# Transformer layer: cross-attention, self-attention, GELU MLP and block-quantised feed-forward

A Trainium2 kernel in raw Bass, and a series of changes to it. Each change is traced through the code, then its result is given.

The kernel runs its phases over 16 batches of 128 rows and passes data between them through internal DRAM tensors. In cross_phase the pool splits each context chunk into a high and a low part, and the tensor engine projects keys and values through `proj` with `split_matmul`. The same engine computes scores twice: once in `top`, so that the vector engine can take the maxima, and once in `score`, for the scalar engine's exponentials. While batch i is weighed into `acc` and the pool adds up its exponentials for the denominators, the keys, values and maxima of batch i + 1 are prepared in the same macro. Each engine has its own instruction stream. Counting semaphores that start at `START`, with waits written as a batch offset plus an index, order the reuse of `scores`, `proj`, `v_t`, `probsT` and `total`.

## The inputs

The reference program's inputs, by name, type and shape:

~~~text
x: float32 [16, 128, 512]
ctx_1024: float32 [16, 2048, 512]
L0_xattn_wq: float32 [512, 512]
L0_xattn_bq: float32 [512]
L0_xattn_wk: float32 [512, 512]
L0_xattn_bk: float32 [512]
L0_xattn_wv: float32 [512, 512]
L0_xattn_bv: float32 [512]
L0_xattn_wo: float32 [512, 512]
L0_xattn_bo: float32 [512]
L0_attn_ln1_scale: float32 [512]
L0_attn_ln1_bias: float32 [512]
L0_attn_wq: float32 [512, 16, 32]
L0_attn_wk: float32 [512, 16, 32]
L0_attn_wv: float32 [512, 16, 32]
L0_attn_wo: float32 [16, 32, 512]
L0_attn_ln2_scale: float32 [512]
L0_attn_ln2_bias: float32 [512]
L0_attn_w1: float32 [512, 2048]
L0_attn_b1: float32 [2048]
L0_attn_w2: float32 [2048, 512]
L0_attn_b2: float32 [512]
L0_ffn_w_gate: float32 [1408, 512]
L0_ffn_w_up: float32 [1408, 512]
L0_ffn_w_down: float32 [512, 1408]
~~~

## The kernel

This version passes the check below. Parts that the changes do not touch are left out, as marked.

~~~python
import numpy as np
import concourse.bass as bass
from concourse import mybir
from contextlib import ExitStack
F32 = mybir.dt.float32
F32R = mybir.dt.float32r
ACT = mybir.ActivationFunctionType
ALU = mybir.AluOpType
AX = mybir.AxisListType
P = 128
B, S, D = 16, 128, 512
KEYS = 2048
NH, DH = 16, 32
DC = D // P
HG = P // DH
KC = 512
NKC = KEYS // KC
KT = KEYS // P
TPC = KC // P
MT = 4
START = 1
CUTS = ((0, 0), (0, 1), (1, 0))
class Scope:
# ... lines 24 to 26 left out
    def sb(self, name, shape, dtype=F32):
        return self.stack.enter_context(self.nc.sbuf_tensor(f"{self.tag}_{name}", shape, dtype))
    def ps(self, name, shape):
        return self.stack.enter_context(self.nc.psum_tensor(f"{self.tag}_{name}", shape, F32))
    def sem(self, name):
        self.sems.append(self.nc.alloc_semaphore(f"{self.tag}_{name}"))
        return self.sems[-1]
    def block(self):
        with self.nc.Block() as first:
            @first.gpsimd
            def _(pool):
                for sem in self.sems:
                    pool.sem_inc(sem, START)
        return self.stack.enter_context(self.nc.Block())
def looped(nc, eng, start, end):
    return nc.Fori(start, end, engines=[eng.engine], hint_back_edge=True)
def split_matmul(pe, out, lhs, rhs, first=True, last=True):
    for n, (a, b) in enumerate(CUTS):
        mm = pe.matmul(out, lhs[a], rhs[b], start=first and n == 0, stop=last and n == 2)
    return mm
NORM_LINKS = 6
def norm_stats(dve, src, st, eps, chain, before, var_ready):
    dve.bn_stats(st[:, 0:6], src).then_inc(chain, 1)
    dve.wait_ge(chain, before + 1)
    halves = st[:, 0:6].rearrange("p (e k) -> p k e", e=2)
    dve.tensor_reduce(st[:, 6:8], halves[:, 1:3], AX.X, ALU.add).then_inc(chain, 1)
    dve.tensor_tensor(st[:, 10:11], st[:, 1:2], st[:, 4:5], ALU.subtract).then_inc(chain, 1)
    dve.wait_ge(chain, before + 3)
    dve.tensor_scalar(st[:, 8:9], st[:, 6:7], 0.5, None, ALU.mult).then_inc(chain, 1)
    dve.tensor_scalar(st[:, 7:8], st[:, 7:8], 1.0 / D, eps, ALU.mult, ALU.add).then_inc(chain, 1)
    dve.tensor_scalar(st[:, 10:11], st[:, 10:11], st[:, 10:11], 0.25, ALU.mult, ALU.mult).then_inc(chain, 1)
    dve.wait_ge(chain, before + 6)
    dve.tensor_tensor(st[:, 9:10], st[:, 7:8], st[:, 10:11], ALU.add).then_inc(var_ready, 1)
def q_phase(nc, x, wq, bq, ident, q_all):
    scale = float(DH) ** -0.5
    with ExitStack() as stack:
# ... lines 63 to 86 left out
        NM = B // MT
        block = sc.block()
        @block.sync
        def _(sp):
            def load_x(m):
                for j in range(MT):
                    sp.dma_start(x_t[:, j], x_v[m][:, j]).then_inc(x_loaded[j], 16)
            def store_q(m):
                for g in range(DC):
                    sp.wait_ge(q_ready, START + m * DC + (g + 1))
                    sp.dma_start(q_v[m][g], q_out[:, g % 2]).then_inc(stored[g % 2], 16)
            load_x(0)
            sp.dma_start(w_raw[:], wq).then_inc(loaded, 16)
            sp.dma_start(b_t[:], bq).then_inc(loaded, 16)
            sp.dma_start(id_t[:], ident).then_inc(loaded, 16)
            with looped(nc, sp, 0, NM - 1) as m:
                sp.wait_ge(y_ready, START + m * MT + MT)
                load_x(m + 1)
                store_q(m)
            store_q(NM - 1)
            for k in range(2):
                sp.wait_ge(stored[k], START + 16 * NM * DC // 2)
        @block.gpsimd
        def _(pool):
            pool.memset(half[:], -0.5).then_inc(half_set, 1)
            pool.wait_ge(half_set, START + 1)
            with looped(nc, pool, 0, NM) as m:
                pool.wait_ge(var_ready, START + m * MT + MT)
                pool.tensor_tensor(rstd[:], st[:, :, 9], half[:], ALU.pow).then_inc(rstd_ready, 1)
        @block.scalar
        def _(act):
            act.wait_ge(loaded, START + 48)
            for c in range(DC):
                act.activation(w[0][:, c], w_raw[:, c], ACT.Copy).then_inc(w_hi, 1)
            act.mul(bs_t[:], b_t[:], scale).then_inc(bias_ready, 1)
            act.wait_ge(bias_ready, START + 1)
            with looped(nc, act, 0, NM) as m:
                for j in range(MT):
                    act.wait_ge(turned, START + m * MT + (j + 1))
                    act.activation(yT[0][:, :, j * S:(j + 1) * S],
                                   tr[:, j].rearrange("p (c s) -> p c s", c=DC), ACT.Copy).then_inc(yT_hi, 1)
                for g in range(DC):
                    act.wait_ge(projected, START + m * DC + (g + 1))
                    if g >= 2:
                        act.wait_ge(stored[g % 2], START + m * 32 + 16)
                    else:
                        act.wait_ge(stored[g % 2], START + m * 32)
                    act.activation(q_out[:, g % 2].rearrange("p j s -> p (j s)"), pr[:, g], ACT.Identity,
                                   bias=bs_t[:, g:g + 1], scale=scale).then_inc(q_ready, 1)
        @block.vector
        def _(dve):
            def stats(m):
                dve.wait_ge(rstd_ready, START + m)
                for j in range(MT):
                    dve.wait_ge(x_loaded[j], START + m * 16 + 16)
                    norm_stats(dve, x_t[:, j], st[:, j], 1e-5, chain, START + m * MT * NORM_LINKS + j * NORM_LINKS,
                               var_ready)
            def normalise(m):
                dve.wait_ge(rstd_ready, START + m + 1)
                dve.wait_ge(turned, START + m * MT)
                for j in range(MT):
                    dve.tensor_scalar(y_t[:, j], x_t[:, j], st[:, j, 8:9], rstd[:, j:j + 1],
                                      ALU.subtract, ALU.mult).then_inc(y_ready, 1)
            def macro(m, last=False):
                for j in range(MT):
                    dve.wait_ge(yT_hi, START + m * MT + (j + 1))
                    hi = yT[0][:, :, j * S:(j + 1) * S]
                    dve.tensor_tensor(yT[1][:, :, j * S:(j + 1) * S], tr[:, j].rearrange("p (c s) -> p c s", c=DC),
                                      hi.bitcast(F32), ALU.subtract).then_inc(yT_ready, 1)
                if not last:
                    stats(m + 1)
                    normalise(m + 1)
            stats(0)
            normalise(0)
            for c in range(DC):
                dve.wait_ge(w_hi, START + c + 1)
                dve.tensor_tensor(w[1][:, c], w_raw[:, c], w[0][:, c].bitcast(F32), ALU.subtract).then_inc(w_ready, 1)
            with looped(nc, dve, 0, NM - 1) as m:
                macro(m)
            macro(NM - 1, last=True)
        @block.tensor
        def _(pe):
            pe.wait_ge(loaded, START + 48)
            with looped(nc, pe, 0, NM) as m:
                for j in range(MT):
                    pe.wait_ge(y_ready, START + m * MT + (j + 1))
                    pe.wait_ge(yT_ready, START + m * MT)
                    for c in range(DC):
                        t = pe.transpose(tr[:, j, c * P:(c + 1) * P], y_t[:, j, c * P:(c + 1) * P], id_t[:])
                    t.then_inc(turned, 1)
                pe.wait_ge(yT_ready, START + m * MT + MT)
                pe.wait_ge(w_ready, START + DC)
                pe.wait_ge(q_ready, START + m * DC)
                for g in range(DC):
                    for c in range(DC):
                        mm = split_matmul(pe, pr[:, g], [k[:, c, g * P:(g + 1) * P] for k in w],
                                          [k[:, c] for k in yT], c == 0, c == DC - 1)
                    mm.then_inc(projected, 1)
def await_count(eng, sem, value):
    if not isinstance(value, int) or value > 0:
        eng.wait_ge(sem, START + value)
def cross_phase(nc, ctx, wk, bk, wv, bv, ident, q_all, attT):
    NS = NKC * DC
    ADDS = NS - DC
# ... lines 191 to 197 left out
    with ExitStack() as stack:
# ... lines 199 to 234 left out
        turned, shift_ready = sc.sem("turned"), sc.sem("shift_ready")
        scored, exped, pv_done = sc.sem("scored"), sc.sem("exped"), sc.sem("pv_done")
        paired, summed, added, den_done = sc.sem("paired"), sc.sem("summed"), sc.sem("added"), sc.sem("den_done")
        recip_ready, normed, out_ready, stored = (
            sc.sem("recip_ready"), sc.sem("normed"), sc.sem("out_ready"), sc.sem("stored"))
        def rows(j):
            return slice(j * DH, (j + 1) * DH)
        def cols(n, m):
            return slice(n * m, (n + 1) * m)
        block = sc.block()
        @block.sync
        def _(sp):
            def load_ctx(n, c):
                await_count(sp, ctx_ready, n * NKC + c)
                sp.dma_start(ctx_raw[:], ctx[n][c]).then_inc(ctx_loaded, 16)
            def load_q_max(n):
                await_count(sp, m_done, n * NS)
                sp.dma_start(q_max[:], q_all[n].rearrange("g p s -> p g s")).then_inc(q_max_loaded, 16)
            def load_q(i):
                await_count(sp, scored, i * NS)
                sp.dma_start(q_t[:], q_all[i].rearrange("g p s -> p g s")).then_inc(q_loaded, 16)
            def store(i):
                sp.wait_ge(out_ready, START + (i + 1))
                sp.dma_start(attT[i], out_t[:]).then_inc(stored, 16)
            def macro(i, ahead=True):
                load_ctx(i + 1, 1)
                load_q_max(i + 1)
                load_ctx(i + 1, 2)
                load_ctx(i + 1, 3)
                if ahead:
                    load_ctx(i + 2, 0)
                load_q(i + 1)
                store(i)
            sp.dma_start(probsT[:, 0].rearrange("p j t s -> p (j t s)"), wk.rearrange("p c n -> p (c n)")).then_inc(loaded, 16)
            load_ctx(0, 0)
            load_q_max(0)
# ... lines 271 to 280 left out
        def _(pool):
            def split_ctx(n, c):
                pool.wait_ge(ctx_loaded, START + (n * NKC + c + 1) * 16)
                await_count(pool, v_done, n * KT + (c - 1) * TPC)
                pool.tensor_tensor(ctx_t[0][:, c % 2], ctx_raw[:], one[:].to_broadcast([P, DC, KC]),
                                   ALU.mult).then_inc(ctx_hi, 1)
                pool.wait_ge(ctx_hi, START + n * NKC + (c + 1))
                pool.tensor_tensor(ctx_t[1][:, c % 2], ctx_raw[:], ctx_t[0][:, c % 2].bitcast(F32),
                                   ALU.subtract).then_inc(ctx_ready, 1)
            def add_up(i, s):
                pool.wait_ge(exped, START + i * NS + (s + 1))
                pool.wait_ge(summed, START + i * NS + s)
                pool.tensor_tensor(pairs[:], probsT[:, s % 2, :, 0:2], probsT[:, s % 2, :, 2:4], ALU.add).then_inc(paired, 1)
                pool.wait_ge(paired, START + i * NS + (s + 1))
                if s < DC:
                    pool.wait_ge(den_done, START + i)
                    pool.tensor_tensor(total[:, s], pairs[:, :, 0], pairs[:, :, 1], ALU.add).then_inc(summed, 1)
                else:
                    pool.wait_ge(added, START + i * ADDS + (s - DC))
                    pool.tensor_tensor(part[:], pairs[:, :, 0], pairs[:, :, 1], ALU.add).then_inc(summed, 1)
                    pool.wait_ge(summed, START + i * NS + (s + 1))
                    pool.tensor_tensor(total[:, s % DC], total[:, s % DC], part[:], ALU.add).then_inc(added, 1)
            def add_bias(i):
                pool.wait_ge(normed, START + (i + 1))
                pool.wait_ge(stored, START + i * 16)
                pool.tensor_tensor(out_t[:].rearrange("p (g s) -> p g s", g=DC),
                                   recip[:].rearrange("p (g s) -> p g s", g=DC),
                                   bv_t[:].rearrange("p (g o) -> p g o", o=1).to_broadcast([P, DC, S]),
                                   ALU.add).then_inc(out_ready, 1)
            def macro(i, own=True, ahead=True):
                for s in range(NS):
                    add_up(i, s)
                    if own and s in (1, 5, 9):
                        split_ctx(i + 1, (s + 3) // 4)
                    if ahead and s == 13:
                        split_ctx(i + 2, 0)
                add_bias(i)
            pool.memset(one[:], 1.0).then_inc(set_up, 1)
            pool.memset(ones[:], 1.0).then_inc(set_up, 1)
            pool.memset(shift_in[:], 0.0).then_inc(set_up, 1)
            pool.wait_ge(set_up, START + 3)
            for c in range(NKC):
                split_ctx(0, c)
            split_ctx(1, 0)
            pool.wait_ge(loaded, START + 16 * 5)
            with looped(nc, pool, 0, B - 2) as i:
                macro(i)
            macro(B - 2, ahead=False)
            macro(B - 1, own=False, ahead=False)
        @block.scalar
        def _(act):
            def item(n, kind, c, t):
                if kind == "k":
                    act.wait_ge(k_done, START + n * NS + (c * DC + t + 1))
                    act.activation(k_t[:, t, cols(c, KC)], proj[:, t % 2], ACT.Identity,
                                   bias=bk_t[:, t:t + 1]).then_inc(k_ready, 1)
                else:
                    act.wait_ge(v_done, START + n * KT + (c * TPC + t + 1))
                    act.activation(v_t[:, c * TPC + t, :], proj[:, t % 2], ACT.Copy).then_inc(v_ready, 1)
            def exp(i, s):
                act.wait_ge(scored, START + i * NS + (s + 1))
                act.wait_ge(pv_done, START + i * NS + max(s - 1, 0))
                act.wait_ge(paired, START + i * NS + max(s - 1, 0))
                act.activation(probsT[:, s % 2].rearrange("p j t s -> p (j t s)"),
                               scores[:].rearrange("p j n -> p (j n)"), ACT.Exp).then_inc(exped, 1)
            def copy_shift(n):
                act.wait_ge(turned, START + (n + 1))
                act.activation(shift[:], scores[:, 0, 0:S], ACT.Copy).then_inc(shift_ready, 1)
            def macro(i, own=True):
                for s in range(NS):
                    exp(i, s)
                    if own:
                        for it in items(s):
                            item(i + 1, *it)
                if own:
                    for v in range(TPC):
                        item(i + 1, "v", NKC - 1, v)
                    copy_shift(i + 1)
            act.dma_start(total[:].rearrange("p g j s -> p (g j s)"), wv.rearrange("p c n -> p (c n)")).then_inc(loaded, 16)
            act.dma_start(bk_t[:], bk).then_inc(loaded, 16)
            act.dma_start(bv_t[:], bv).then_inc(loaded, 16)
            act.dma_start(id_t[:], ident).then_inc(loaded, 16)
            act.wait_ge(loaded, START + 16 * 5)
            for raw, w in ((probsT[:, 0].rearrange("p j t s -> p (j t s)"), wk_t), (total[:].rearrange("p g j s -> p (g j s)"), wv_t)):
                act.activation(w[0][:].rearrange("p c n -> p (c n)"), raw, ACT.Copy).then_inc(w_hi, 1)
            act.wait_ge(w_ready, START + 2)
            for c in range(NKC):
                for g in range(DC):
                    item(0, "k", c, g)
                for v in range(TPC):
                    item(0, "v", c, v)
            copy_shift(0)
            with looped(nc, act, 0, B - 1) as i:
                macro(i)
            macro(B - 1, own=False)
        @block.vector
        def _(dve):
            def maximum(n, m):
                c, g = divmod(m, DC)
                dve.wait_ge(m_done, START + n * NS + (m + 1))
                dve.tensor_reduce(maxima[:, c, cols(g, HG)], scores[:], AX.X, ALU.max).then_inc(maxed, 1)
            def negate(n):
                dve.wait_ge(maxed, START + n * NS + NS)
                dve.tensor_reduce(neg_max[:], maxima[:].rearrange("p c h -> p h c"), AX.X, ALU.max,
                                  negate=True).then_inc(negated, 1)
                dve.wait_ge(negated, START + (n + 1))
                await_count(dve, turned, n)
                by_row = neg_max[:].rearrange("p (g j) -> p j g", g=DC)
                slots = shift_in[:].rearrange("p (j r) -> p j r", r=DH)
                dve.tensor_copy(slots[:, :, 0:2 * DC:2].bitcast(F32R), by_row).then_inc(shift_cols, 1)
                dve.wait_ge(shift_cols, START + 2 * n + 1)
                dve.tensor_tensor(slots[:, :, 1:2 * DC:2], by_row, slots[:, :, 0:2 * DC:2],
                                  ALU.subtract).then_inc(shift_cols, 1)
            def normalise(i):
                dve.wait_ge(den_done, START + (i + 1))
                dve.wait_ge(out_ready, START + i)
                dve.reciprocal(recip[:], den[:].rearrange("p g s -> p (g s)")).then_inc(recip_ready, 1)
                dve.wait_ge(recip_ready, START + (i + 1))
                dve.tensor_tensor(recip[:], acc[:].rearrange("p g s -> p (g s)"), recip[:],
                                  ALU.mult).then_inc(normed, 1)
            def macro(i, own=True):
                if own:
                    for m in range(NS):
                        maximum(i + 1, m)
                    negate(i + 1)
                normalise(i)
            for k, (raw, w) in enumerate(((probsT[:, 0].rearrange("p j t s -> p (j t s)"), wk_t),
                                          (total[:].rearrange("p g j s -> p (g j s)"), wv_t))):
                dve.wait_ge(w_hi, START + k + 1)
                dve.tensor_tensor(w[1][:].rearrange("p c n -> p (c n)"), raw,
                                  w[0][:].rearrange("p c n -> p (c n)").bitcast(F32), ALU.subtract).then_inc(w_ready, 1)
            for g in range(DC):
                dve.tensor_reduce(pick_col[:, g:g + 1], id_t[:].rearrange("p (j r) -> p j r", r=DH)[:, :, 2 * g:2 * g + 2],
                                  AX.XY, ALU.add).then_inc(picked, 1)
                dve.wait_ge(picked, START + 2 * g + 1)
                dve.tensor_copy(pick[:, g], pick_col[:, g:g + 1].to_broadcast([P, P])).then_inc(picked, 1)
            dve.wait_ge(set_up, START + 3)
            for c in range(NKC):
                for g in range(DC):
                    maximum(0, c * DC + g)
            negate(0)
            with looped(nc, dve, 0, B - 1) as i:
                macro(i)
            macro(B - 1, own=False)
        @block.tensor
        def _(pe):
            def item(n, kind, c, t):
                if kind == "k":
                    if t == 0:
                        pe.wait_ge(ctx_ready, START + n * NKC + (c + 1))
                    if t >= 2:
                        pe.wait_ge(k_ready, START + n * NS + (c * DC + t - 1))
                    else:
                        await_count(pe, v_ready, n * KT + ((c - 1) * TPC + t + 3))
                    for d in range(DC):
                        mm = split_matmul(pe, proj[:, t % 2], [w[:, d, cols(t, P)] for w in wk_t],
                                          [x[:, c % 2, d] for x in ctx_t], d == 0, d == DC - 1)
                    mm.then_inc(k_done, 1)
                else:
                    if t >= 2:
                        pe.wait_ge(v_ready, START + n * KT + (c * TPC + t - 1))
                    else:
                        pe.wait_ge(k_ready, START + n * NS + (c * DC + t + 3))
                    for d in range(DC):
                        mm = split_matmul(pe, proj[:, t % 2], [x[:, c % 2, d, cols(t, P)] for x in ctx_t],
                                          [w[:, d] for w in wv_t], d == 0, d == DC - 1)
                    mm.then_inc(v_done, 1)
            def top(n, m):
                c, g = divmod(m, DC)
                pe.wait_ge(k_ready, START + n * NS + (m + 1))
                if m == 0:
                    pe.wait_ge(q_max_loaded, START + (n + 1) * 16)
                for j in range(HG):
                    mm = pe.matmul(scores[:, j], q_max[rows(j), g], k_t[rows(j), g, cols(c, KC)], start=True, stop=True)
                mm.then_inc(m_done, 1)
            def score(i, s):
# ... lines 457 to 468 left out
                mm.then_inc(scored, 1)
            def weigh(i, s):
                c, g = divmod(s, DC)
                pe.wait_ge(exped, START + i * NS + (s + 1))
                if s == 0:
                    pe.wait_ge(normed, START + i)
                if g == 0:
                    pe.wait_ge(v_ready, START + i * KT + (c + 1) * TPC)
                for t in range(TPC):
                    for j in range(HG):
                        mm = pe.matmul(acc[rows(j), g], v_t[:, c * TPC + t, cols(g * HG + j, DH)], probsT[:, s % 2, j, t],
                                       start=s == 0 and t == 0, stop=s == NS - 1 and t == TPC - 1)
                mm.then_inc(pv_done, 1)
            def denominators(i):
                pe.wait_ge(added, START + (i + 1) * ADDS)
                pe.wait_ge(recip_ready, START + i)
                for j in range(HG):
                    mm = pe.matmul(den[rows(j)], ones[:], total[:, :, j], start=True, stop=True)
                mm.then_inc(den_done, 1)
            def turn(n):
                pe.wait_ge(shift_cols, START + 2 * n + 2)
                pe.transpose(scores[:, 0, 0:P], shift_in[:], id_t[:]).then_inc(turned, 1)
            def macro(i, own=True):
                for s in range(NS):
                    if own and s > DC:
                        pe.wait_ge(maxed, START + (i + 1) * NS + (s - DC))
                    elif s:
                        pe.wait_ge(exped, START + i * NS + s)
                    score(i, s)
                    if s:
                        weigh(i, s - 1)
                    todo = items(s) if own else []
                    for it in todo[:1]:
                        item(i + 1, *it)
                    if own and s >= DC:
                        pe.wait_ge(exped, START + i * NS + (s + 1))
                        top(i + 1, s - DC)
                    for it in todo[1:]:
                        item(i + 1, *it)
                weigh(i, NS - 1)
                if own:
                    for v in range(TPC):
                        m = NS - DC + v
                        pe.wait_ge(maxed, START + (i + 1) * NS + m)
                        top(i + 1, m)
                        item(i + 1, "v", NKC - 1, v)
                    denominators(i)
                    turn(i + 1)
                else:
                    denominators(i)
            pe.wait_ge(w_ready, START + 2)
            pe.wait_ge(picked, START + 2 * DC)
            pe.wait_ge(set_up, START + 3)
            for c in range(NKC):
                for g in range(DC):
                    item(0, "k", c, g)
                for v in range(TPC):
                    item(0, "v", c, v)
                    await_count(pe, maxed, c * DC + v)
                    top(0, c * DC + v)
            turn(0)
            with looped(nc, pe, 0, B - 1) as i:
                macro(i)
            macro(B - 1, own=False)
PRODUCT_ORDER = (2, 3, 0, 1)
UNROLL = 4
class Tile:
    def __init__(self, n, k):
        self.n, self.k = n, k
    def back(self, d):
        return Tile(self.n + (self.k - d) // UNROLL, (self.k - d) % UNROLL)
    def count(self, per=1, plus=0):
        return self.n * (UNROLL * per) + (self.k * per + plus)
    def ring(self, n):
        return self.k % n
    def exists(self):
        return not isinstance(self.n, int) or 0 <= self.n < B // UNROLL
def pipeline(nc, eng, step, depth):
    for k in range(UNROLL):
        step(Tile(0, k))
# ... lines 549 to 553 left out
def self_phase(nc, att, x, wo, bo, ln1, w_qkv, wo2, ln2, ident, resid, y2):
    eps_k = 0.001
    with ExitStack() as stack:
# ... lines 557 to 642 left out
        def _(pool):
# ... lines 644 to 653 left out
            def step(s):
                if s.exists():
                    pool.wait_ge(x_loaded[s.ring(2)], START + s.back(s.ring(2)).count(8, 16))
                    await_count(pool, x1_ready, s.count(plus=-1))
                    pool.tensor_tensor(xbo[:, s.ring(2)], x_t[:, s.ring(2)], rows["bo"][:],
                                       ALU.add).then_inc(xbo_ready, 1)
                if s.exists():
                    rsqrt(0, s)
                    pool.wait_ge(u_ready, START + s.count(plus=1))
                    pool.tensor_tensor(xu[:, s.k], x1[:], u[:, s.k], ALU.add).then_inc(xu_ready, 1)
                    rsqrt(1, s)
                    pool.wait_ge(yn_ready, START + s.count(plus=1))
                    pool.tensor_tensor(ys[:], yn[:], rows["s1"][:], ALU.mult).then_inc(ys_ready, 1)
                    pool.wait_ge(ys_ready, START + s.count(plus=1))
                    await_count(pool, t2, s.count(plus=-1))
                    pool.tensor_tensor(y[:, s.ring(2)], ys[:], rows["b1"][:], ALU.add).then_inc(y_ready, 1)
                e = s.back(3)
                if e.exists():
# ... lines 672 to 675 left out
                    await_count(pool, z_stored[e.ring(2)], e.back(e.ring(2)).count(8))
                    pool.tensor_tensor(z_out[:, e.ring(2)], zs[:], rows["b2"][:], ALU.add).then_inc(z_ready, 1)
            pipeline(nc, pool, step, 3)
        @block.scalar
# ... lines 680 to 711 left out
        def _(dve):
            def stats(k, src, s):
                norm_stats(dve, src, st[:, k], 1e-5 if k == 0 else 1e-6, linked[k], START + s.count(NORM_LINKS),
                           var[k])
            def normalise(k, dst, src, s, done):
                dve.wait_ge(rstd_ready[k], START + s.count(plus=1))
                dve.tensor_scalar(dst, src, st[:, k, 8:9], rstd[:, k:k + 1], ALU.subtract,
                                  ALU.mult).then_inc(done, 1)
# ... lines 720 to 731 left out
            def step(s):
# ... lines 733 to 756 left out
                if s.exists():
                    dve.wait_ge(m1, START + s.count(plus=1))
                    dve.wait_ge(xbo_ready, START + s.count(plus=1))
                    await_count(dve, xu_ready, s.count())
                    dve.tensor_tensor(x1[:], bank[2][:], xbo[:, s.ring(2)], ALU.add).then_inc(x1_ready, 1)
                    dve.wait_ge(x1_ready, START + s.count(plus=1))
                    stats(0, x1[:], s)
# ... lines 764 to 769 left out
                if e.exists():
                    dve.wait_ge(qkv, START + e.count(3, 1))
                    dve.tensor_scalar(phi_q[:], bank[0][:], 0.0, eps_k, ALU.max, ALU.add).then_inc(q_ready, 1)
                e = s.back(2)
                if e.exists():
# ... lines 775 to 777 left out
                if e.exists():
                    dve.wait_ge(m3, START + e.count(plus=1))
                    dve.tensor_tensor(xm[:], bank[2][:], u[:, e.k], ALU.add).then_inc(xm_ready, 1)
                    dve.wait_ge(xu_ready, START + e.count(plus=1))
                    await_count(dve, r_stored[e.ring(2)], e.back(e.ring(2)).count(8))
                    dve.tensor_tensor(r_out[:, e.ring(2)], bank[2][:], xu[:, e.k], ALU.add).then_inc(r_ready, 1)
                    dve.wait_ge(xm_ready, START + e.count(plus=1))
                    stats(2, xm[:], e)
# ... lines 786 to 788 left out
                if e.exists():
                    dve.wait_ge(t3, START + e.count(2, 2))
                    dve.tensor_scalar(kT[:], bank[6][:], eps_k, None, ALU.add).then_inc(kT_ready, 1)
                for n in weights_behind(s):
                    weights_lo(n)
            pipeline(nc, dve, step, 3)
        @block.tensor
        def _(pe):
# ... lines 797 to 818 left out
            def step(s):
# ... lines 820 to 843 left out
                if e.exists():
                    pe.wait_ge(anT_hi, START + e.count(plus=1))
                    pe.wait_ge(anT_lo, START + e.count(plus=1))
                    pe.wait_ge(x1_ready, START + (s.count(plus=1) if s.exists() else B))
                    if not s.exists():
                        await_count(pe, r_ready, e.count())
# ... lines 850 to 876 left out
HID = 2048
FT = HID // P
FF = 1408
BLOCK = 16
WCOLS = 3 * FF * D // P
QW = 384
QPIECES = WCOLS // QW
QPER = QPIECES // (B // MT)
QLINKS = 8
# ... lines 886 to 889 left out
def block_scales(dve, src, sc4, width, chain, before):
    nb = width // BLOCK
    amax, scl, rec, rec_less = (a[:, 0:nb] for a in sc4)
    dve.tensor_reduce(amax, in_blocks(src), AX.X, ALU.max, apply_absolute_value=True).then_inc(chain, 1)
    dve.wait_ge(chain, before + 1)
    dve.tensor_scalar(scl, amax, 1.0 / 6.0, 1e-12, ALU.mult, ALU.max).then_inc(chain, 1)
# ... lines 896 to 899 left out
def to_grid(dve, z, mag, chain, before, done):
# ... lines 901 to 905 left out
    dve.scalar_tensor_tensor(out=z, in0=mag, scalar=1.5 * 2.0 ** 22, in1=z, op0=ALU.mult,
                             op1=ALU.add).then_inc(chain, 1)
    dve.wait_ge(chain, before + 3)
    dve.scalar_tensor_tensor(out=z, in0=mag, scalar=-1.5 * 2.0 ** 22, in1=z, op0=ALU.mult,
                             op1=ALU.add).then_inc(done, 1)
def quantise(dve, dst, src, mag, sc4, width, chain, before, rounded, rounded_before):
    nb = width // BLOCK
# ... lines 913 to 919 left out
def mlp_phase(nc, y2, w1, b1, w2, b2, ident, w_ff, resid, x2, wq_ff):
    with ExitStack() as stack:
# ... lines 922 to 944 left out
        NM = B // MT
# ... lines 946 to 955 left out
        def _(sp):
            def load_weights(f):
                await_count(sp, w_ready, 2 * (f - 1))
                sp.dma_start(w_raw[:, f % 2, 0].rearrange("p (c n) -> p c n", c=DC), w1[f]).then_inc(w_loaded[f % 2], 16)
                sp.dma_start(w_raw[:, f % 2, 1], w2[:, f]).then_inc(w_loaded[f % 2], 16)
            def macro(m, first=False, last=False):
                if not first:
                    sp.wait_ge(out_ready, START + m * MT)
                    sp.dma_start(r_t[:], r_v[m]).then_inc(r_loaded, 16)
                    sp.dma_start(x2_v[m - 1], out_t[:]).then_inc(stored, 16)
                for f in range(FT):
                    if first and f + 2 < FT:
                        load_weights(f + 2)
                    if f < QPER:
                        await_count(sp, ff_ready, m * QPER + max(f - 1, 0))
                        sp.dma_start(ff_src[:, f % 2], ff_v[m][f]).then_inc(ff_loaded[f % 2], 16)
                    if f == 1 and not last:
                        sp.wait_ge(turned, START + m * MT + MT)
                        sp.dma_start(y_t[:], y_v[m + 1]).then_inc(y_loaded, 16)
                    if 1 <= f <= QPER:
                        sp.wait_ge(ff_ready, START + m * QPER + f)
                        sp.dma_start(ffq_v[m][f - 1], ff_dst[:, (f - 1) % 2]).then_inc(ff_stored[(f - 1) % 2], 16)
# ... lines 978 to 994 left out
        def _(pool):
            for f in range(FT):
                for n, (raw, w) in enumerate(weight_halves(f)):
                    pool.wait_ge(w_hi, START + 2 * f + n + 1)
                    pool.tensor_tensor(w[1], raw, w[0].bitcast(F32), ALU.subtract).then_inc(w_ready, 1)
            pool.wait_ge(loaded, START + 48)
            with looped(nc, pool, 0, NM) as m:
                pool.wait_ge(r_loaded, START + m * 16 + 16)
                for j in range(MT):
                    pool.tensor_tensor(r_t[:, j], r_t[:, j], b2_t[:], ALU.add).then_inc(rb_ready, 1)
        @block.scalar
        def _(act):
# ... lines 1007 to 1010 left out
            def input_hi(m, j):
                act.wait_ge(turned, START + m * MT + (j + 1))
                act.activation(yT[0][:, :, j * S:(j + 1) * S], tr[:, j % 2].rearrange("p (c s) -> p c s", c=DC),
                               ACT.Copy).then_inc(yT_hi, 1)
            def macro(m, first=False, last=False):
                for f in range(FT):
                    if first and 1 <= f < FT - 1:
                        split_weights(f + 1)
                    act.wait_ge(hid_done, START + m * FT + (f + 1))
                    act.wait_ge(h_lo, START + m * FT + max(f - 1, 0))
                    act.activation(hf[:, f % 2], hid[:, f % 2], ACT.Gelu_apprx_tanh,
                                   bias=b1_t[:, f:f + 1]).then_inc(gelu_done, 1)
                    act.wait_ge(gelu_done, START + m * FT + (f + 1))
                    act.activation(hT[0][:, f % 2], hf[:, f % 2], ACT.Copy).then_inc(h_hi, 1)
                if not last:
                    for j in range(MT):
                        input_hi(m + 1, j)
# ... lines 1028 to 1037 left out
        def _(dve):
            def input_lo(m, j):
                dve.wait_ge(yT_hi, START + m * MT + (j + 1))
                dve.tensor_tensor(yT[1][:, :, j * S:(j + 1) * S], tr[:, j % 2].rearrange("p (c s) -> p c s", c=DC),
                                  yT[0][:, :, j * S:(j + 1) * S].bitcast(F32), ALU.subtract).then_inc(yT_lo, 1)
            def macro(m, last=False):
                for f in range(FT):
                    dve.wait_ge(h_hi, START + m * FT + (f + 1))
                    dve.tensor_tensor(hT[1][:, f % 2], hf[:, f % 2], hT[0][:, f % 2].bitcast(F32),
                                      ALU.subtract).then_inc(h_lo, 1)
                    if f < QPER:
                        q = m * QPER + f
                        dve.wait_ge(ff_loaded[f % 2], START + m * 16 * ((QPER + 1 - f % 2) // 2) + 16 * (f // 2 + 1))
                        dve.wait_ge(ff_stored[f % 2], START + m * 16 * ((QPER + 1 - f % 2) // 2) + 16 * (f // 2))
                        quantise(dve, ff_dst[:, f % 2], ff_src[:, f % 2], ff_mag[:], sc4, QW, q_chain,
                                 START + q * QLINKS, rounded, START + q).then_inc(ff_ready, 1)
                if not last:
                    for j in range(MT):
                        input_lo(m + 1, j)
                dve.wait_ge(rb_ready, START + m * MT + MT)
                dve.wait_ge(stored, START + m * 16)
                for j in range(MT):
                    dve.wait_ge(acc_done, START + m * MT + (j + 1))
                    dve.tensor_tensor(out_t[:, j], acc[:, j], r_t[:, j], ALU.add).then_inc(out_ready, 1)
            for j in range(MT):
                input_lo(0, j)
# ... lines 1064 to 1068 left out
        def _(pe):
            pe.wait_ge(loaded, START + 48)
            def turn(m, j):
                pe.wait_ge(y_loaded, START + m * 16 + 16)
                pe.wait_ge(yT_lo, START + m * MT + max(j - 1, 0))
                for c in range(DC):
                    mm = pe.transpose(tr[:, j % 2, c * P:(c + 1) * P], y_t[:, j, c * P:(c + 1) * P], id_t[:])
                mm.then_inc(turned, 1)
            def macro(m, first=False, last=False):
                def hidden(f):
                    if first:
# ... lines 1080 to 1112 left out
FC = FF // P
CHUNKS = ((0, 512), (512, 512), (1024, 384))
def ffn_phase(nc, x2, wq_ff, ident, out):
    with ExitStack() as stack:
# ... lines 1117 to 1171 left out
        def _(sp):
            sp.dma_start(id_t[:], ident).then_inc(set_up, 16)
            for t, cols, src, width in loads:
                await_count(sp, w_turned, pieces_before(t - 3))
                sp.dma_start(w_in[t % 4][:, cols], src.rearrange("(p n) -> p n", n=width)).then_inc(w_loaded[t % 4], 16)
            def step(s):
                if s.exists():
                    await_count(sp, out_ready, s.count(plus=-3))
                    sp.dma_start(x_t[:, s.k], x_v[s.n][s.k]).then_inc(x_loaded[s.k], 16)
                e = s.back(3)
                if e.exists():
                    sp.wait_ge(out_ready, START + e.count(plus=1))
                    sp.dma_start(out_v[e.n][e.k], out_t[:, e.ring(2)]).then_inc(stored[e.ring(2)], 16)
            pipeline(nc, sp, step, 3)
            for k in range(2):
                sp.wait_ge(stored[k], START + 8 * B)
# ... lines 1188 to 1222 left out
        def _(act):
# ... lines 1224 to 1227 left out
            def step(s):
                e1, e2 = s.back(1), s.back(2)
                for g in range(3):
# ... lines 1231 to 1236 left out
                    if e2.exists():
                        c, m = CHUNKS[g]
                        b = (3 * e2.k + g) % 2
                        act.wait_ge(th, START + e2.count(3, g + 1))
                        act.activation(hT[0][:, c:c + m], bank[4 + b][:, 0:m], ACT.Copy).then_inc(hT_hi, 1)
                if s.exists():
# ... lines 1243 to 1246 left out
        def _(dve):
# ... lines 1248 to 1256 left out
            def step(s):
# ... lines 1258 to 1271 left out
                for g in range(3):
# ... lines 1273 to 1280 left out
                    if e2.exists():
                        b = (3 * e2.k + g) % 2
                        dve.wait_ge(hT_hi, START + e2.count(3, g + 1))
                        dve.tensor_tensor(hT[1][:, cols], bank[4 + b][:, 0:m], hT[0][:, cols].bitcast(F32),
                                          ALU.subtract).then_inc(hT_lo, 1)
                    if e1.exists():
                        dve.wait_ge(h_ready, START + e1.count(3, g + 1))
# ... lines 1288 to 1302 left out
        def _(pe):
# ... lines 1304 to 1312 left out
            def step(s):
                e1, e2 = s.back(1), s.back(2)
                for g in range(3):
# ... lines 1316 to 1327 left out
                    if e2.exists():
                        b = (3 * e2.k + g) % 2
                        pe.wait_ge(hq_ready, START + e2.count(3, g + 1))
                        await_count(pe, hT_lo, e2.count(3, g - 1))
                        for n in range(m // P):
                            mm = pe.transpose(bank[4 + b][:, n * P:(n + 1) * P],
                                              hq[:, e2.ring(2), col + n * P:col + (n + 1) * P], id_t[:])
                        mm.then_inc(th, 1)
                if s.exists():
                    pe.wait_ge(xq_ready, START + s.count(plus=1))
                    await_count(pe, xT_lo, s.count())
                    for c in range(DC):
                        mm = pe.transpose(bank[6][:, c * P:(c + 1) * P], xq[:, s.ring(2), c * P:(c + 1) * P], id_t[:])
                    mm.then_inc(tx, 1)
                if e2.exists():
                    pe.wait_ge(hT_lo, START + e2.count(3, 3))
                    await_count(pe, out_ready, e2.count())
                    for c in range(FC):
                        mm = split_matmul(pe, bank[7][:], [a[:, c * P:(c + 1) * P] for a in hT],
                                          [a[:, c] for a in dT], c == 0, c == FC - 1)
                    mm.then_inc(down, 1)
            pipeline(nc, pe, step, 2)
def build_program(nc, a, out):
    q_all = nc.dram_tensor("q_all", [B, DC, P, S], F32, kind="Internal").ap()
    attT = nc.dram_tensor("attT", [B, P, DC * S], F32, kind="Internal").ap()
    resid, y2, x2 = (nc.dram_tensor(n, [B, S, D], F32, kind="Internal").ap() for n in ("resid", "y2", "x2"))
    wq_ff = nc.dram_tensor("wq_ff", [P, WCOLS], F32, kind="Internal").ap()
    q_phase(nc, a["x"], a["xwq"], a["xbq"], a["ident"], q_all)
# ... lines 1356 to 1361 left out
def kernel(x, ctx_1024, L0_xattn_wq, L0_xattn_bq, L0_xattn_wk, L0_xattn_bk, L0_xattn_wv, L0_xattn_bv, L0_xattn_wo,
# ... lines 1363 to 1391 left out
    for name, array in arrays.items():
        array = np.ascontiguousarray(array)
        in_map[f"in_{name}"] = array
        aps[name] = nc.dram_tensor(f"in_{name}", array.shape, mybir.dt.from_np(array.dtype),
                                   kind="ExternalInput").ap()
    out = nc.dram_tensor("out", (B, S, D), F32, kind="ExternalOutput").ap()
# ... lines 1398 to 1401 left out
~~~

## The check

Each version is built for the chip and then run in the instruction-level simulator with its race detector on. The run must end, and the outputs must be finite and agree with the reference within bounds. A version can fail by a data race (a PSUM bank conflict among them), a semaphore race, a deadlock, NaN or inf, wrong values, a read of memory that it has not written, or a refusal by the build. The simulator fills memory that was never written with NaN and refuses most reads of bytes that still belong to an earlier tile.

## Change 1, to the kernel above

~~~diff
--- before.py
+++ after.py
@@ -241,6 +241,19 @@
             return slice(j * DH, (j + 1) * DH)
         def cols(n, m):
             return slice(n * m, (n + 1) * m)
+        def add_up(eng, i, s):
+            eng.wait_ge(exped, START + i * NS + (s + 1))
+            eng.wait_ge(summed, START + i * NS + s)
+            eng.tensor_tensor(pairs[:], probsT[:, s % 2, :, 0:2], probsT[:, s % 2, :, 2:4], ALU.add).then_inc(paired, 1)
+            eng.wait_ge(paired, START + i * NS + (s + 1))
+            if s < DC:
+                eng.wait_ge(den_done, START + i)
+                eng.tensor_tensor(total[:, s], pairs[:, :, 0], pairs[:, :, 1], ALU.add).then_inc(summed, 1)
+            else:
+                eng.wait_ge(added, START + i * ADDS + (s - DC))
+                eng.tensor_tensor(part[:], pairs[:, :, 0], pairs[:, :, 1], ALU.add).then_inc(summed, 1)
+                eng.wait_ge(summed, START + i * NS + (s + 1))
+                eng.tensor_tensor(total[:, s % DC], total[:, s % DC], part[:], ALU.add).then_inc(added, 1)
         block = sc.block()
         @block.sync
         def _(sp):
@@ -287,19 +300,6 @@
                 pool.wait_ge(ctx_hi, START + n * NKC + (c + 1))
                 pool.tensor_tensor(ctx_t[1][:, c % 2], ctx_raw[:], ctx_t[0][:, c % 2].bitcast(F32),
                                    ALU.subtract).then_inc(ctx_ready, 1)
-            def add_up(i, s):
-                pool.wait_ge(exped, START + i * NS + (s + 1))
-                pool.wait_ge(summed, START + i * NS + s)
-                pool.tensor_tensor(pairs[:], probsT[:, s % 2, :, 0:2], probsT[:, s % 2, :, 2:4], ALU.add).then_inc(paired, 1)
-                pool.wait_ge(paired, START + i * NS + (s + 1))
-                if s < DC:
-                    pool.wait_ge(den_done, START + i)
-                    pool.tensor_tensor(total[:, s], pairs[:, :, 0], pairs[:, :, 1], ALU.add).then_inc(summed, 1)
-                else:
-                    pool.wait_ge(added, START + i * ADDS + (s - DC))
-                    pool.tensor_tensor(part[:], pairs[:, :, 0], pairs[:, :, 1], ALU.add).then_inc(summed, 1)
-                    pool.wait_ge(summed, START + i * NS + (s + 1))
-                    pool.tensor_tensor(total[:, s % DC], total[:, s % DC], part[:], ALU.add).then_inc(added, 1)
             def add_bias(i):
                 pool.wait_ge(normed, START + (i + 1))
                 pool.wait_ge(stored, START + i * 16)
@@ -307,10 +307,10 @@
                                    recip[:].rearrange("p (g s) -> p g s", g=DC),
                                    bv_t[:].rearrange("p (g o) -> p g o", o=1).to_broadcast([P, DC, S]),
                                    ALU.add).then_inc(out_ready, 1)
-            def macro(i, own=True, ahead=True):
+            def macro(i, ahead=True):
                 for s in range(NS):
-                    add_up(i, s)
-                    if own and s in (1, 5, 9):
+                    add_up(pool, i, s)
+                    if s in (1, 5, 9):
                         split_ctx(i + 1, (s + 3) // 4)
                     if ahead and s == 13:
                         split_ctx(i + 2, 0)
@@ -326,7 +326,7 @@
             with looped(nc, pool, 0, B - 2) as i:
                 macro(i)
             macro(B - 2, ahead=False)
-            macro(B - 1, own=False, ahead=False)
+            add_bias(B - 1)
         @block.scalar
         def _(act):
             def item(n, kind, c, t):
@@ -347,15 +347,16 @@
                 act.wait_ge(turned, START + (n + 1))
                 act.activation(shift[:], scores[:, 0, 0:S], ACT.Copy).then_inc(shift_ready, 1)
             def macro(i, own=True):
+                copy_shift(i)
+                item(i, "v", NKC - 1, TPC - 1)
                 for s in range(NS):
                     exp(i, s)
                     if own:
                         for it in items(s):
                             item(i + 1, *it)
                 if own:
-                    for v in range(TPC):
+                    for v in range(TPC - 1):
                         item(i + 1, "v", NKC - 1, v)
-                    copy_shift(i + 1)
             act.dma_start(total[:].rearrange("p g j s -> p (g j s)"), wv.rearrange("p c n -> p (c n)")).then_inc(loaded, 16)
             act.dma_start(bk_t[:], bk).then_inc(loaded, 16)
             act.dma_start(bv_t[:], bv).then_inc(loaded, 16)
@@ -367,9 +368,8 @@
             for c in range(NKC):
                 for g in range(DC):
                     item(0, "k", c, g)
-                for v in range(TPC):
+                for v in range(TPC if c < NKC - 1 else TPC - 1):
                     item(0, "v", c, v)
-            copy_shift(0)
             with looped(nc, act, 0, B - 1) as i:
                 macro(i)
             macro(B - 1, own=False)
@@ -398,11 +398,10 @@
                 dve.wait_ge(recip_ready, START + (i + 1))
                 dve.tensor_tensor(recip[:], acc[:].rearrange("p g s -> p (g s)"), recip[:],
                                   ALU.mult).then_inc(normed, 1)
-            def macro(i, own=True):
-                if own:
-                    for m in range(NS):
-                        maximum(i + 1, m)
-                    negate(i + 1)
+            def macro(i):
+                for m in range(NS):
+                    maximum(i + 1, m)
+                negate(i + 1)
                 normalise(i)
             for k, (raw, w) in enumerate(((probsT[:, 0].rearrange("p j t s -> p (j t s)"), wk_t),
                                           (total[:].rearrange("p g j s -> p (g j s)"), wv_t))):
@@ -421,7 +420,9 @@
             negate(0)
             with looped(nc, dve, 0, B - 1) as i:
                 macro(i)
-            macro(B - 1, own=False)
+            for s in range(NS):
+                add_up(dve, B - 1, s)
+            normalise(B - 1)
         @block.tensor
         def _(pe):
             def item(n, kind, c, t):
@@ -442,6 +443,8 @@
                     else:
                         pe.wait_ge(k_ready, START + n * NS + (c * DC + t + 3))
                     for d in range(DC):
+                        if (c, t, d) == (NKC - 1, TPC - 1, DC - 1):
+                            turn(n)
                         mm = split_matmul(pe, proj[:, t % 2], [x[:, c % 2, d, cols(t, P)] for x in ctx_t],
                                           [w[:, d] for w in wv_t], d == 0, d == DC - 1)
                     mm.then_inc(v_done, 1)
@@ -489,6 +492,7 @@
                 pe.wait_ge(shift_cols, START + 2 * n + 2)
                 pe.transpose(scores[:, 0, 0:P], shift_in[:], id_t[:]).then_inc(turned, 1)
             def macro(i, own=True):
+                item(i, "v", NKC - 1, TPC - 1)
                 for s in range(NS):
                     if own and s > DC:
                         pe.wait_ge(maxed, START + (i + 1) * NS + (s - DC))
~~~

The change gives add_up an engine argument, runs the last batch's sums on the vector engine, puts copy_shift(i) and then the last "v" item at the head of the scalar macro and that item at the head of the tensor macro, and calls turn(n) inside that tensor item. Two things are to be checked: whether the shift_cols count that turn awaits depends only on top calls issued before it, and whether tensor issues each batch's last "v" item and turn exactly once.

`turn(n)` begins with `pe.wait_ge(shift_cols, START + 2 * n + 2)`, and its new call stands in front of the `d == 3` matmuls of item ("v", 3, 3). Both shift_cols increments of batch 0 come from `negate(0)`, which waits for sixteen maxed counts. The last is `maximum(0, 15)`, which waits for m_done `START + 16`, that is 17. The tensor prologue still runs `item(0, "v", c, v)` before `top(0, c * DC + v)`. At c = 3, v = 3 only tops 0 to 14 have been issued, so m_done stops at 16.

The circle closes. Tensor holds inside the item with `top(0, 15)` behind it, vector holds `maximum(0, 15)` at m_done 16 of 17, and `negate(0)` stands behind that on vector. This is a deadlock.

The second place fails too. Batch 0 meets the item in the prologue and at the head of `macro(0)`, and `turn(0)` remains, which makes three turned increments. The closing loop and `turn(i + 1)` do the same for later batches. All of that lies behind the blocked prologue item, so the m_done wait is met first.

Verdict: it deadlocks.

Result: the version deadlocked.

~~~text
DeadlockException: Deadlock detected!
simulate(): machine quiescent with 18 timeline(s) still parked — deadlock:
  Core 0: DVE waits for PE, PE waits for DVE.
  The program has branches, so an instruction said to be still to come may never run.
  Core 0: DVE is stuck at I-1520 (TensorReduce, kernel.py:381): x_m_done (Sem114) is 16 and must be >= 17. PE I-2268 (Matmult, kernel
~~~

## Change 2, to the kernel above

This one passes the check and is taken as given; a later change starts from it.

~~~diff
--- before.py
+++ after.py
@@ -241,6 +241,19 @@
             return slice(j * DH, (j + 1) * DH)
         def cols(n, m):
             return slice(n * m, (n + 1) * m)
+        def add_up(eng, i, s):
+            eng.wait_ge(exped, START + i * NS + (s + 1))
+            eng.wait_ge(summed, START + i * NS + s)
+            eng.tensor_tensor(pairs[:], probsT[:, s % 2, :, 0:2], probsT[:, s % 2, :, 2:4], ALU.add).then_inc(paired, 1)
+            eng.wait_ge(paired, START + i * NS + (s + 1))
+            if s < DC:
+                eng.wait_ge(den_done, START + i)
+                eng.tensor_tensor(total[:, s], pairs[:, :, 0], pairs[:, :, 1], ALU.add).then_inc(summed, 1)
+            else:
+                eng.wait_ge(added, START + i * ADDS + (s - DC))
+                eng.tensor_tensor(part[:], pairs[:, :, 0], pairs[:, :, 1], ALU.add).then_inc(summed, 1)
+                eng.wait_ge(summed, START + i * NS + (s + 1))
+                eng.tensor_tensor(total[:, s % DC], total[:, s % DC], part[:], ALU.add).then_inc(added, 1)
         block = sc.block()
         @block.sync
         def _(sp):
~~~

## Change 3, to the kernel above

~~~diff
--- before.py
+++ after.py
@@ -523,10 +523,10 @@
                 for g in range(DC):
                     item(0, "k", c, g)
                 for v in range(TPC):
-                    item(0, "v", c, v)
+                    if c < NKC - 1 or v < TPC - 1:
+                        item(0, "v", c, v)
                     await_count(pe, maxed, c * DC + v)
                     top(0, c * DC + v)
-            turn(0)
             with looped(nc, pe, 0, B - 1) as i:
                 macro(i)
             macro(B - 1, own=False)
@@ -1340,9 +1340,10 @@
                         mm = pe.transpose(bank[6][:, c * P:(c + 1) * P], xq[:, s.ring(2), c * P:(c + 1) * P], id_t[:])
                     mm.then_inc(tx, 1)
                 if e2.exists():
-                    pe.wait_ge(hT_lo, START + e2.count(3, 3))
                     await_count(pe, out_ready, e2.count())
                     for c in range(FC):
+                        if c * P in (CHUNKS[g][0] for g in range(3)):
+                            pe.wait_ge(hT_lo, START + e2.count(3, c * P // 512 + 1))
                         mm = split_matmul(pe, bank[7][:], [a[:, c * P:(c + 1) * P] for a in hT],
                                           [a[:, c] for a in dT], c == 0, c == FC - 1)
                     mm.then_inc(down, 1)
~~~

The change drops the last "v" item and turn(0) from the tensor prologue of cross_phase, and splits the hT_lo wait of the ffn_phase down projection into one per chunk. Two things are to be checked: whether the tensor queue still supplies every v_done and turned count that the scalar prologue awaits, and whether each hT slice is complete before the matmul that reads it.

The scalar prologue still runs `item(0, "v", c, v)` for sixteen tiles, and tile (3, 3) waits for v_done `START + 16`, that is 17. The tensor prologue now issues fifteen, so v_done stops at 16. Behind that wait, `copy_shift(0)` wants turned `START + 1`, and `turn(0)` is gone.

The next "v" items on tensor belong to batch 1. With t < 2 they wait for k_ready of at least `START + 19`; with t >= 2 they wait for v_ready of at least `START + 17`. The scalar prologue has posted `START + 16` and `START + 15`, and it posts more only after its v_done wait. At s = 1 tensor also waits for exped, which needs `exp(0, 0)` behind the same wait. Scalar waits for tensor and tensor for scalar: a deadlock, met before the missing turned count.

In ffn_phase, `c * P` is 0, 512 and 1024 at c = 0, 4 and 8, with waits for counts 1, 2 and 3 of hT_lo. Vector posts one per g, in order and after hT_hi, so that place holds.

Verdict: it deadlocks.

Result: the version deadlocked.

~~~text
DeadlockException: Deadlock detected!
simulate(): machine quiescent with 43 timeline(s) still parked — deadlock:
  core 0 I-1311: parked on SemWait { wait: SyncWait { sync_type: semaphore, id: 112, ant_name: Some("x_v_done"), wait_mode: sem_ge_imm, wait_value: Some(17), wait_reg: None }, receive_overhead_ns: 8 }
  core 0 I-1313: parked on DeviceAcquire { device: Engine { engine: Activation, component: WAIT_STAGE }, role: OTHER, parts: DeviceParts { mask: 65535, mode: 0 } }
  core 0 I-1315: parked on DeviceAcquire { device: Engine { engine: Activation, component: WAIT_STAGE }, role: OTHER, parts: DeviceParts { mask: 65535, mode: 0 } }
[cut]
~~~

## Change 4, on top of change 2

~~~diff
--- before.py
+++ after.py
@@ -300,19 +300,6 @@
                 pool.wait_ge(ctx_hi, START + n * NKC + (c + 1))
                 pool.tensor_tensor(ctx_t[1][:, c % 2], ctx_raw[:], ctx_t[0][:, c % 2].bitcast(F32),
                                    ALU.subtract).then_inc(ctx_ready, 1)
-            def add_up(i, s):
-                pool.wait_ge(exped, START + i * NS + (s + 1))
-                pool.wait_ge(summed, START + i * NS + s)
-                pool.tensor_tensor(pairs[:], probsT[:, s % 2, :, 0:2], probsT[:, s % 2, :, 2:4], ALU.add).then_inc(paired, 1)
-                pool.wait_ge(paired, START + i * NS + (s + 1))
-                if s < DC:
-                    pool.wait_ge(den_done, START + i)
-                    pool.tensor_tensor(total[:, s], pairs[:, :, 0], pairs[:, :, 1], ALU.add).then_inc(summed, 1)
-                else:
-                    pool.wait_ge(added, START + i * ADDS + (s - DC))
-                    pool.tensor_tensor(part[:], pairs[:, :, 0], pairs[:, :, 1], ALU.add).then_inc(summed, 1)
-                    pool.wait_ge(summed, START + i * NS + (s + 1))
-                    pool.tensor_tensor(total[:, s % DC], total[:, s % DC], part[:], ALU.add).then_inc(added, 1)
             def add_bias(i):
                 pool.wait_ge(normed, START + (i + 1))
                 pool.wait_ge(stored, START + i * 16)
@@ -320,10 +307,10 @@
                                    recip[:].rearrange("p (g s) -> p g s", g=DC),
                                    bv_t[:].rearrange("p (g o) -> p g o", o=1).to_broadcast([P, DC, S]),
                                    ALU.add).then_inc(out_ready, 1)
-            def macro(i, own=True, ahead=True):
+            def macro(i, ahead=True):
                 for s in range(NS):
-                    add_up(i, s)
-                    if own and s in (1, 5, 9):
+                    add_up(pool, i, s)
+                    if s in (1, 5, 9):
                         split_ctx(i + 1, (s + 3) // 4)
                     if ahead and s == 13:
                         split_ctx(i + 2, 0)
@@ -339,7 +326,7 @@
             with looped(nc, pool, 0, B - 2) as i:
                 macro(i)
             macro(B - 2, ahead=False)
-            macro(B - 1, own=False, ahead=False)
+            add_bias(B - 1)
         @block.scalar
         def _(act):
             def item(n, kind, c, t):
@@ -360,15 +347,16 @@
                 act.wait_ge(turned, START + (n + 1))
                 act.activation(shift[:], scores[:, 0, 0:S], ACT.Copy).then_inc(shift_ready, 1)
             def macro(i, own=True):
+                item(i, "v", NKC - 1, TPC - 1)
+                copy_shift(i)
                 for s in range(NS):
                     exp(i, s)
                     if own:
                         for it in items(s):
                             item(i + 1, *it)
                 if own:
-                    for v in range(TPC):
+                    for v in range(TPC - 1):
                         item(i + 1, "v", NKC - 1, v)
-                    copy_shift(i + 1)
             act.dma_start(total[:].rearrange("p g j s -> p (g j s)"), wv.rearrange("p c n -> p (c n)")).then_inc(loaded, 16)
             act.dma_start(bk_t[:], bk).then_inc(loaded, 16)
             act.dma_start(bv_t[:], bv).then_inc(loaded, 16)
@@ -380,9 +368,8 @@
             for c in range(NKC):
                 for g in range(DC):
                     item(0, "k", c, g)
-                for v in range(TPC):
+                for v in range(TPC if c < NKC - 1 else TPC - 1):
                     item(0, "v", c, v)
-            copy_shift(0)
             with looped(nc, act, 0, B - 1) as i:
                 macro(i)
             macro(B - 1, own=False)
@@ -411,11 +398,10 @@
                 dve.wait_ge(recip_ready, START + (i + 1))
                 dve.tensor_tensor(recip[:], acc[:].rearrange("p g s -> p (g s)"), recip[:],
                                   ALU.mult).then_inc(normed, 1)
-            def macro(i, own=True):
-                if own:
-                    for m in range(NS):
-                        maximum(i + 1, m)
-                    negate(i + 1)
+            def macro(i):
+                for m in range(NS):
+                    maximum(i + 1, m)
+                negate(i + 1)
                 normalise(i)
             for k, (raw, w) in enumerate(((probsT[:, 0].rearrange("p j t s -> p (j t s)"), wk_t),
                                           (total[:].rearrange("p g j s -> p (g j s)"), wv_t))):
@@ -434,7 +420,9 @@
             negate(0)
             with looped(nc, dve, 0, B - 1) as i:
                 macro(i)
-            macro(B - 1, own=False)
+            for s in range(NS):
+                add_up(dve, B - 1, s)
+            normalise(B - 1)
         @block.tensor
         def _(pe):
             def item(n, kind, c, t):
@@ -455,6 +443,8 @@
                     else:
                         pe.wait_ge(k_ready, START + n * NS + (c * DC + t + 3))
                     for d in range(DC):
+                        if (c, t, d) == (NKC - 1, TPC - 1, DC - 1):
+                            turn(n)
                         mm = split_matmul(pe, proj[:, t % 2], [x[:, c % 2, d, cols(t, P)] for x in ctx_t],
                                           [w[:, d] for w in wv_t], d == 0, d == DC - 1)
                     mm.then_inc(v_done, 1)
@@ -502,6 +492,7 @@
                 pe.wait_ge(shift_cols, START + 2 * n + 2)
                 pe.transpose(scores[:, 0, 0:P], shift_in[:], id_t[:]).then_inc(turned, 1)
             def macro(i, own=True):
+                item(i, "v", NKC - 1, TPC - 1)
                 for s in range(NS):
                     if own and s > DC:
                         pe.wait_ge(maxed, START + (i + 1) * NS + (s - DC))
@@ -524,11 +515,9 @@
                         m = NS - DC + v
                         pe.wait_ge(maxed, START + (i + 1) * NS + m)
                         top(i + 1, m)
-                        item(i + 1, "v", NKC - 1, v)
-                    denominators(i)
-                    turn(i + 1)
-                else:
-                    denominators(i)
+                        if v < TPC - 1:
+                            item(i + 1, "v", NKC - 1, v)
+                denominators(i)
             pe.wait_ge(w_ready, START + 2)
             pe.wait_ge(picked, START + 2 * DC)
             pe.wait_ge(set_up, START + 3)
@@ -536,10 +525,10 @@
                 for g in range(DC):
                     item(0, "k", c, g)
                 for v in range(TPC):
-                    item(0, "v", c, v)
+                    if c < NKC - 1 or v < TPC - 1:
+                        item(0, "v", c, v)
                     await_count(pe, maxed, c * DC + v)
                     top(0, c * DC + v)
-            turn(0)
             with looped(nc, pe, 0, B - 1) as i:
                 macro(i)
             macro(B - 1, own=False)
~~~

The change moves each batch's last "v" item to the head of the scalar and tensor macros, calls turn(n) within that tensor item, and runs the last batch's add_up on the vector engine. Two things are to be checked: whether turn may write scores there while the proj accumulation stays intact, and whether add_up's waits order the vector engine's use of pairs, part and total after the pool's.

The item sums into `proj[:, 1]`, 512 fp32 columns, which is one full 2 KiB bank. `scores[:, j]` also takes 512 columns per matmul, so the transpose into `scores[:, 0, 0:P]` lands in another bank. The Trainium skill's page "PSUM — Partial Sum Buffer" states that a starting matmul clears bits only in the bank it writes, so the sums of d = 0 to 2 stand and d = 3 adds to them. `turn(n)` waits for shift_cols `START + 2 * n + 2`, which `negate(n)` posts after sixteen maxed counts, and `top(n, 15)` is issued ahead of the item. Vector's reads of `scores` are therefore over.

The pool posts 16 summed and 12 added per batch, 240 and 180 over batches 0 to 14. Vector's `add_up(dve, B - 1, 0)` waits for summed `START + 240`, after the pool's last read of `pairs`. Its `total` writes wait for den_done `START + 15`, which `denominators(14)` posts after added `START + 180`. Its first `part` write, at s = 4, waits for that same added count. Twelve further adds bring added to `START + 192` for `denominators(15)`.

Verdict: it passes the check.

Result: the version passed the check.

## Change 5, on top of change 4

~~~diff
--- before.py
+++ after.py
@@ -443,8 +443,6 @@
                     else:
                         pe.wait_ge(k_ready, START + n * NS + (c * DC + t + 3))
                     for d in range(DC):
-                        if (c, t, d) == (NKC - 1, TPC - 1, DC - 1):
-                            turn(n)
                         mm = split_matmul(pe, proj[:, t % 2], [x[:, c % 2, d, cols(t, P)] for x in ctx_t],
                                           [w[:, d] for w in wv_t], d == 0, d == DC - 1)
                     mm.then_inc(v_done, 1)
@@ -493,6 +491,7 @@
                 pe.transpose(scores[:, 0, 0:P], shift_in[:], id_t[:]).then_inc(turned, 1)
             def macro(i, own=True):
                 item(i, "v", NKC - 1, TPC - 1)
+                turn(i)
                 for s in range(NS):
                     if own and s > DC:
                         pe.wait_ge(maxed, START + (i + 1) * NS + (s - DC))
@@ -509,7 +508,6 @@
                         top(i + 1, s - DC)
                     for it in todo[1:]:
                         item(i + 1, *it)
-                weigh(i, NS - 1)
                 if own:
                     for v in range(TPC):
                         m = NS - DC + v
@@ -517,6 +515,7 @@
                         top(i + 1, m)
                         if v < TPC - 1:
                             item(i + 1, "v", NKC - 1, v)
+                weigh(i, NS - 1)
                 denominators(i)
             pe.wait_ge(w_ready, START + 2)
             pe.wait_ge(picked, START + 2 * DC)
~~~

The change moves turn out of the last "v" item to just after it in the tensor macro, and moves weigh(i, NS - 1) behind the loop of closing top and item calls. Two things are to be checked: whether turn(i) finds scores free and precedes its reader copy_shift(i), and whether weigh(i, NS - 1) reads v_t before the scalar engine writes batch i + 1 there.

`turn(i)` waits for shift_cols `START + 2 * i + 2`, which `negate(i)` posts after sixteen maxed counts, so vector's reads of `scores` for batch i have ended. Scalar's macro waits for v_done from the item and then, in `copy_shift(i)`, for turned `START + (i + 1)`. Tensor posts each of them once, ahead of `score(i, 0)`. This place holds.

`weigh(i, NS - 1)` has c = 3, g = 3 and reads `v_t` tiles 12 to 15 of batch i. The closing loop now issues `item(i + 1, "v", NKC - 1, v)` for v = 0, 1, 2 ahead of it, and on each v_done scalar's `act.activation(v_t[:, c * TPC + t, :], ...)` writes tile 12, 13 or 14 with batch i + 1.

The item with t = 2 waits for v_ready `START + (i + 1) * 16 + 13`, which of these three tiles covers tile 12 alone: that tile already holds the wrong batch. The copy into tile 13 posts count 14, and tensor waits for it nowhere before `weigh`, whose own v_ready wait is under `if g == 0`. The t = 1 read of tile 13 is unordered against that write, a data race already in `macro(0)`.

Verdict: it fails with a data race.

Result: the version failed with a data race.

~~~text
RaceCondition: Single-core race (core 0)
READ(x_v) without proper synchronization with prior op WRITE(x_v) which is Activation instruction #122, but this READ is only synchronized with Activation instructions through #121.
Prior Instruction I-1397 : ACT Activation wait:S[x_v_done]>=R[Activation_tmp_1378] out=[dt.float32@x_v_set+6656:[[8192, 128], [1, 512]]] in=[dt.float32@x_proj_set+512:[[1024, 128], [1, 512]], 0, 1, 0] func=ActivationFunctionType.Copy  update:S[x_v_ready]++1
Current Instruction I-3473 :  PE Matmult out=[dt.float32@x_acc_set+384:[[512, 32], [1, 128]]] in=[dt.float32@x_probsT_set+2176:[[4096, 128], [1, 128]], dt.float32@x_v_set+7040:[[8192, 128], [1, 32]]] start_tensor_calc=False stop_tensor_calc=False tile_size=(128, 32) tile_position=(0, 0) 
~~~

## Change 6, on top of change 4

~~~diff
--- before.py
+++ after.py
@@ -347,8 +347,8 @@
                 act.wait_ge(turned, START + (n + 1))
                 act.activation(shift[:], scores[:, 0, 0:S], ACT.Copy).then_inc(shift_ready, 1)
             def macro(i, own=True):
+                copy_shift(i)
                 item(i, "v", NKC - 1, TPC - 1)
-                copy_shift(i)
                 for s in range(NS):
                     exp(i, s)
                     if own:
@@ -493,6 +493,7 @@
                 pe.transpose(scores[:, 0, 0:P], shift_in[:], id_t[:]).then_inc(turned, 1)
             def macro(i, own=True):
                 item(i, "v", NKC - 1, TPC - 1)
+                turn(i)
                 for s in range(NS):
                     if own and s > DC:
                         pe.wait_ge(maxed, START + (i + 1) * NS + (s - DC))
~~~

The change puts copy_shift(i) ahead of the last "v" item in the scalar macro, and adds a turn(i) call after that item in the tensor macro. Two things are to be checked: whether the tensor item reaches its turned increment without needing anything the scalar engine posts after copy_shift(i), and whether turned rises by the one per batch that copy_shift and negate count on.

The tensor item ("v", 3, 3) waits for v_ready `START + i * 16 + 14`. Scalar has posted 15 for that batch before it enters `macro(i)`, in its prologue or in the closing loop of `macro(i - 1)`. The inner `turn(n)` then waits only for shift_cols from vector's `negate`. Nothing behind `copy_shift(i)` is needed, so the swap on scalar blocks nothing.

The item still contains `turn(n)`, and `turn(i)` now follows it, so turned rises by two per batch. `copy_shift(0)` waits for turned `START + 1`, which the first transpose satisfies, and then reads `scores[:, 0, 0:S]`. Tensor goes on with the three `split_matmul` products of d = 3 and issues the second transpose into `scores[:, 0, 0:P]`. Its only wait, shift_cols `START + 2`, is already met.

No line orders that write against the scalar read. Both touch the one bank of `scores[:, 0]` on all partitions, and the Trainium skill's page "PSUM — Partial Sum Buffer" says that the hardware raises an error there rather than arbitrating, whether or not the two touch the same bytes. This is a data race in the first batch.

Verdict: it fails with a data race.

Result: the version failed with a data race.

~~~text
PsumBankConflict: PSUM bank conflict (core 0): Activation READ(x_scores) and the earlier PE WRITE(x_scores) both use PSUM bank 0, partitions 0-31, and nothing orders them: the earlier instruction is PE instruction #706 and engine Activation is only synchronized with PE instructions through #702. Two engines may not access one 2048-byte PSUM bank within the same 32-partition quadrant at the same time, reads included and whether or not their bytes overlap (here partitions 0-127 on PE and 0-127 on Activation): the bank is one single-ported RAM per partition and the hardware does not arbitrate. On trn2 the NEFF runs to completion and NRT reports TRAINIUM_NC_ERROR_TYPE_PSUM_COLLISION (NRT_EXEC_COMPLETED_WITH_ERR, code 1004), a colliding read can return corrupted data and a colliding Activation or DVE write is mostly dropped; measured for every pairing of a PE write, an Activation read or write and a DVE read or write in one block, clean across quadrants and across banks. Order the two with a semaphore wait, or put them on different banks. (neuron-cc's scheduler fences such pairs, in a pass concourse does not run; Tile serializes the accesses to each PSUM bank.)
[cut]
~~~

## Change 7, on top of change 4

~~~diff
--- before.py
+++ after.py
@@ -493,6 +493,7 @@
                 pe.transpose(scores[:, 0, 0:P], shift_in[:], id_t[:]).then_inc(turned, 1)
             def macro(i, own=True):
                 item(i, "v", NKC - 1, TPC - 1)
+                turn(i)
                 for s in range(NS):
                     if own and s > DC:
                         pe.wait_ge(maxed, START + (i + 1) * NS + (s - DC))
@@ -509,7 +510,6 @@
                         top(i + 1, s - DC)
                     for it in todo[1:]:
                         item(i + 1, *it)
-                weigh(i, NS - 1)
                 if own:
                     for v in range(TPC):
                         m = NS - DC + v
@@ -517,6 +517,7 @@
                         top(i + 1, m)
                         if v < TPC - 1:
                             item(i + 1, "v", NKC - 1, v)
+                weigh(i, NS - 1)
                 denominators(i)
             pe.wait_ge(w_ready, START + 2)
             pe.wait_ge(picked, START + 2 * DC)
~~~

The change adds a turn(i) call after the opening "v" item of the tensor macro, and moves weigh(i, NS - 1) behind the loop of closing top and item calls. Two things are to be checked: whether every v_t column that weigh(i, NS - 1) reads still holds batch i, and whether the turn calls of each batch match the turned counts that guard scores and shift_in.

`weigh(i, NS - 1)` reads `v_t` tiles 12 to 15 of batch i. The closing loop now issues `item(i + 1, "v", NKC - 1, v)` for v = 0, 1, 2 first, and scalar answers each v_done by writing tile 12, 13 or 14 with batch i + 1. The t = 2 item waits for v_ready only through tile 12, so the columns need not hold batch i. This fault lies at the end of `macro(0)`.

An earlier one lies at its head. `item(0, "v", 3, 3)` already calls `turn(n)` before its d = 3 matmuls, and `turn(i)` follows it, so each batch posts turned twice while `copy_shift` counts one.

Scalar's item waits for v_done `START + 16`, posted by the last d = 3 matmul. `copy_shift(0)` then finds turned `START + 1` reached by the first transpose and reads `scores[:, 0, 0:S]`. The second transpose writes `scores[:, 0, 0:P]` right after that matmul, held only by shift_cols `START + 2`, which is already met. Tensor's write and scalar's read of one PSUM bank are unordered, a data race met before the `v_t` one.

Verdict: it fails with a data race.

Result: the version failed with a data race.

~~~text
PsumBankConflict: PSUM bank conflict (core 0): Activation READ(x_scores) and the earlier PE WRITE(x_scores) both use PSUM bank 0, partitions 0-31, and nothing orders them: the earlier instruction is PE instruction #706 and engine Activation is only synchronized with PE instructions through #705. Two engines may not access one 2048-byte PSUM bank within the same 32-partition quadrant at the same time, reads included and whether or not their bytes overlap (here partitions 0-127 on PE and 0-127 on Activation): the bank is one single-ported RAM per partition and the hardware does not arbitrate. On trn2 the NEFF runs to completion and NRT reports TRAINIUM_NC_ERROR_TYPE_PSUM_COLLISION (NRT_EXEC_COMPLETED_WITH_ERR, code 1004), a colliding read can return corrupted data and a colliding Activation or DVE write is mostly dropped; measured for every pairing of a PE write, an Activation read or write and a DVE read or write in one block, clean across quadrants and across banks. Order the two with a semaphore wait, or put them on different banks. (neuron-cc's scheduler fences such pairs, in a pass concourse does not run; Tile serializes the accesses to each PSUM bank.)
[cut]
~~~
